# Vision transformer with random-feature attention, routed experts, softmax attention and gated experts

A Trainium2 kernel in raw Bass, and a series of changes to it. Each change is traced through the code, then its result is given.

The kernel runs eight images, 512 tokens in four tiles of 128, through a patch embedding, random-feature attention, 32 routed experts, softmax attention and a second mixture of experts. Each engine has its own queue, and named semaphores order the queues against one another. Normalised tokens lie in `xn`, 256 columns per tile, and TensorE transposes them in two 128-column chunks into `ps`, which ScalarE copies to `xnT`. For the routed experts, Pool gathers 128-row tiles from the DRAM copy `xn_rows` into the four-slot ring `x_rows`, TensorE transposes and multiplies them, and Pool scatters `y_rows` to `y_picks`. VectorE adds every stage's result into `h`, which SP stores to `out` at the end.

## The inputs

The reference program's inputs, by name, type and shape:

~~~text
x: float32 [8, 3, 128, 128]
L0_tok_W: float32 [192, 768]
L0_tok_b: float32 [192]
L0_attn_w_inp: float32 [1, 192, 576]
L0_attn_b_inp: float32 [576]
L0_attn_w_out: float32 [1, 192, 192]
L0_attn_b_out: float32 [192]
L0_attn_omega: float32 [16, 16]
L0_ffn_Wg: float32 [192, 4]
L0_ffn_bg: float32 [4]
L0_ffn_Wge: float32 [4, 192, 8]
L0_ffn_bge: float32 [4, 8]
L0_ffn_W1: float32 [32, 192, 768]
L0_ffn_b1: float32 [32, 768]
L0_ffn_W2: float32 [32, 768, 192]
L0_ffn_b2: float32 [32, 192]
L1_attn_Wq: float32 [192, 192]
L1_attn_bq: float32 [192]
L1_attn_Wk: float32 [192, 192]
L1_attn_bk: float32 [192]
L1_attn_Wv: float32 [192, 192]
L1_attn_bv: float32 [192]
L1_attn_Wo: float32 [192, 192]
L1_attn_bo: float32 [192]
L1_ffn_gate_weight: float32 [8, 192]
L1_ffn_gate_bias: float32 [8]
L1_ffn_w1: float32 [8, 128, 192]
L1_ffn_w2: float32 [8, 192, 128]
L1_ffn_w3: float32 [8, 128, 192]
L1_ffn_sw1: float32 [128, 192]
L1_ffn_sw2: float32 [192, 128]
L1_ffn_sw3: float32 [128, 192]
~~~

## The kernel

This version passes the check below. Parts that the changes do not touch are left out, as marked.

~~~python
import math
from contextlib import ExitStack, nullcontext
import numpy as np
import concourse.bass as bass
from concourse import mybir
F32 = mybir.dt.float32
I32 = mybir.dt.int32
U32 = mybir.dt.uint32
F16 = mybir.dt.float16
ALU = mybir.AluOpType
ACT = mybir.ActivationFunctionType
X = mybir.AxisListType.X
P = 128
NIMG, NCH, IMG, PATCH = 8, 3, 128, 16
SIDE = IMG // PATCH
SEQ = SIDE * SIDE
TOK = NIMG * SEQ
NT = TOK // P
IPT = P // SEQ
D = 192
DA, DB = P, D - P
PD = NCH * PATCH * PATCH
KP = PD // P
H, HD = 12, 16
HPAD = 32
HG = P // HPAD
HB = H // HG
NPAIR = H // 2
VW = HD + 1
LN_EPS = 1e-5
RFM_EPS = 1e-6
G, EG = 4, 8
NE = G * EG
HID = 768
KH = HID // P
PICKS = 4
NOV = (TOK * PICKS) // P - 1
XW = D + DB
RING = 4
STEPS = 8
ROUNDS = NE // STEPS
OV_ROUNDS = -(-NOV // STEPS)
OVPAD = (OV_ROUNDS + 1) * STEPS
IDS_AHEAD = 4
HOT_AHEAD = 5
E1, INTER = 8, 128
N1 = E1 + 1
BIG = 1.0e30
BANK = 512
CONST = {}
# ... lines 51 to 56 left out
NCONST = _at
def shape_constants():
    c = np.zeros((P, NCONST), np.float32)
    def put(name, a):
        c[:, CONST[name][0]:CONST[name][1]] = a
# ... lines 62 to 84 left out
def columns(w, twice=False):
    out = np.zeros((P, 2, w.shape[1]), np.float32)
    out[:, 0], out[0:DB, 1] = w[0:DA], w[DA:D]
    if twice:
        out[DB:P, 1] = w[DA:D]
    return out
def rows_of(v):
    return np.broadcast_to(v[None, :], (P, v.shape[0]))
def by_parity(v):
    return np.repeat(v.reshape(NPAIR, 2, HD).transpose(1, 0, 2).reshape(2, D // 2), SEQ, axis=0)
def packed(*parts):
    return np.ascontiguousarray(np.concatenate([np.asarray(a, np.float32).reshape(a.shape[0], -1) for a in parts], axis=1))
# ... lines 97 to 127 left out
def vit_tower(nc, dram, consts, out, dbg=None):
    es = ExitStack()
    with es:
        def sb(name, shape, dt=F32):
            return es.enter_context(nc.sbuf_tensor(name, shape, dt))
        def sem(name):
            return es.enter_context(nc.semaphore(name))
        xn_rows = nc.dram_tensor("xn_rows", (TOK, XW), F32).ap()
        y_picks = nc.dram_tensor("y_picks", (PICKS * TOK, D), F32).ap()
        cst = sb("cst", [P, NCONST])
        def const(name, rows=P, cols=None):
            a, b = CONST[name]
            return cst[0:rows, a:(b if cols is None else a + cols)]
# ... lines 141 to 145 left out
        def views(tile, *shapes):
            out, at = [], 0
            for shape in shapes:
                n = math.prod(shape)
                v = tile[:, at:at + n]
                out.append(v.rearrange("p (a b) -> p a b", a=shape[0]) if len(shape) == 2 else v)
                at += n
            return out
# ... lines 154 to 168 left out
        stats = sb("stats", [P, NT, 6])
        mv = sb("mv", [P, NT, 2])
        rstd = sb("rstd", [P, NT, 1])
        xn = sb("xn", [P, NT, XW])
        xnT = sb("xnT", [P, 2, TOK])
        qk_pad = sb("qk_pad", [P, NT, 2 * H, HPAD])
# ... lines 175 to 216 left out
        w2 = expert_w[:, :, HID + HID // 2:].rearrange("p u (c d) -> p u c d", c=KH)
        x_rows = sb("x_rows", [P, RING, XW])
        after_exp = fexp[:, :, :, :].rearrange("p t h f -> p (t h f)")
        x_rowsT = after_exp[:, 0:4 * P].rearrange("p (b c n) -> p b c n", b=2, c=2)
        y_rows = after_exp[:, 4 * P:4 * P + RING * D].rearrange("p (u n) -> p u n", u=RING)
        hidden = turned[:, :, :].rearrange("p t n -> p (t n)").rearrange("p (b c n) -> p b c n", b=2, c=KH)
        after_probs = probs[:, :, :, :].rearrange("p t h k -> p (t h k)")
        y_back = qk_padT[:, :, :, :].rearrange("p t j n -> p t (j n)").rearrange("p t (k d) -> p t k d", k=PICKS)
        score, biased = sb("score", [P, NT, E1]), sb("biased", [P, NT, E1])
        group_sum, shut = sb("group_sum", [P, NT, G]), sb("shut", [P, NT, G])
        chosen_1 = [pick_e[:, r, 0, :].rearrange("p (t e) -> p t e", t=NT) for r in range(2)]
        score_sum, cw = sb("score_sum", [P, NT]), sb("cw", [P, NT, E1])
        rope_swap = after_probs.rearrange("p (t n) -> p t n", t=NT)
        silu = after_probs[:, 0:2 * TOK].rearrange("p (b n) -> p b n", b=2)
        gated = after_probs[:, 2 * TOK:4 * TOK].rearrange("p (b n) -> p b n", b=2)
        ps = es.enter_context(nc.psum_tensor("ps", [P, 8, BANK], F32))
        x_in_dma = [sem(f"x_in_dma{t}") for t in range(NT)]
        wtok_dma, const_dma, attn0_rows_dma, attn0_dma, attn1_dma = sem("wtok_dma"), sem("const_dma"), sem("attn0_rows_dma"), sem("attn0_dma"), sem("attn1_dma")
        pads_zeroed, rows_zeroed = sem("pads_zeroed"), sem("rows_zeroed")
        embed_mm = sem("embed_mm")
        h_ready, hb_ready = sem("h_ready"), sem("hb_ready")
        moments, deviation = sem("moments"), sem("deviation")
        xn_ready, xnT_mm, xnT_sb = sem("xn_ready"), sem("xnT_mm"), sem("xnT_sb")
        omega_step, omega_sb = sem("omega_step"), sem("omega_sb")
        w_feat_mm, w_feat_sb = sem("w_feat_mm"), sem("w_feat_sb")
        v_mm, v_sb = sem("v_mm"), sem("v_sb")
        qk_mm, feat_centred, qk_pad_ready = sem("qk_mm"), sem("feat_centred"), sem("qk_pad_ready")
        rope_sum = sem("rope_sum")
        qk_padT_mm, qk_padT_sb = sem("qk_padT_mm"), sem("qk_padT_sb")
        scores_mm, scores_read, centred, probs_exp = sem("scores_mm"), sem("scores_read"), sem("centred"), sem("probs_exp")
        probsT_mm, probsT_sb = sem("probsT_mm"), sem("probsT_sb")
        att_mm, att_ready, attT_mm, attT_sb, proj_mm = sem("att_mm"), sem("att_ready"), sem("attT_mm"), sem("attT_sb"), sem("proj_mm")
        route_dma, xn_dma = sem("route_dma"), sem("xn_dma")
        logits_mm, chosen_ready, counts_mm, count_col_mm = sem("logits_mm"), sem("chosen_ready"), sem("counts_mm"), sem("count_col_mm")
        tables_ready, onehot_ready, ids_mm, ids_sb = sem("tables_ready"), sem("onehot_ready"), sem("ids_mm"), sem("ids_sb")
        pool_may = sem("pool_may")
        gates_centred, gates_exp, comb_ready = sem("gates_centred"), sem("gates_exp"), sem("comb_ready")
# ... lines 254 to 268 left out
        def number_of_ov_tiles(engine):
            engine.wait_ge(tile_info_ready, TILE_INFO)
            return engine.value_load(ov_tiles[0:1, 0:1], min_val=0, max_val=NOV)
        def where_tile(engine, tiles, ov_round, step):
            if ov_round is None or (isinstance(ov_round, int) and ov_round * STEPS + step < 0):
                return nullcontext()
            return engine.If(tiles > ov_round * STEPS + step)
        def is_overflow(ov_round, step):
            return ov_round is not None and not (isinstance(ov_round, int) and ov_round * STEPS + step < 0)
        def expert_of(engine, i, ov_round, step):
            if not is_overflow(ov_round, step):
                return i * STEPS + step
            return engine.value_load(tile_expert[0:1, bass.ds(ov_round * STEPS + step, 1)], min_val=0, max_val=NE - 1)
# ... lines 282 to 294 left out
        def _(sp):
# ... lines 296 to 302 left out
            def load_expert(e, u, done):
                sp.dma_start(expert_w[:, u, :], dram["experts"][bass.ds(e, 1), :, :].rearrange("a p n -> (a p) n")).then_inc(done, 16)
            for u in range(RING):
                load_expert(u, u, w_dma[u])
            sp.dma_start(ffn1[:, :], dram["ffn1_in"]).then_inc(ffn_dma, 16)
            sp.wait_ge(xn_ready, 2 * NT)
            sp.dma_start(xn_rows.rearrange("(t p) d -> p t d", p=P), xn[:, :, :]).then_inc(xn_dma, 16)
            def feed(i, ov_round, first, tiles):
                for u in range(STEPS):
                    with where_tile(sp, tiles, ov_round, u):
                        with where_tile(sp, tiles, ov_round, u + RING):
                            sp.wait_ge(down_mm, i * STEPS + u + 1)
                            load_expert(expert_of(sp, i, ov_round, u + RING), u % RING, w_dma[u % RING])
# ... lines 316 to 318 left out
            y_tok = y_picks[0:PICKS * TOK, :].rearrange("(k t p) d -> t p k d", k=PICKS, p=P)
            for t in range(NT):
                sp.dma_start(y_back[:, t], y_tok[t]).then_inc(y_back_dma[t], 16)
            sp.wait_ge(summed, N1)
            sp.dma_start(out.rearrange("(t i) s d -> (i s) t d", t=NT), h[:, :, :]).then_inc(out_dma, 16)
            sp.wait_ge(out_dma, 16)
        @block.gpsimd
        def _(pool):
            pool.memset(qk_pad[:, :, :, HD:HPAD], 0.0).then_inc(pads_zeroed, 1)
            pool.memset(v_bd[:, :, :, :], 0.0).then_inc(pads_zeroed, 1)
            pool.memset(att[:, :, D:XW], 0.0).then_inc(pads_zeroed, 1)
            pool.memset(xn[:, :, D + 1:XW], 0.0).then_inc(pads_zeroed, 1)
            pool.memset(xn[:, :, D:D + 1], 1.0).then_inc(pads_zeroed, 1)
            pool.wait_ge(pads_zeroed, 5)
            for par in range(2):
                pool.memset(v_bd[par * SEQ:(par + 1) * SEQ, :, :, par * VW + HD:par * VW + HD + 1], 1.0).then_inc(pads_zeroed, 1)
            pool.wait_ge(pads_zeroed, PADS)
            pool.wait_ge(const_dma, 16)
            pool.memset(x_rows[:, :, :], 0.0).then_inc(rows_zeroed, 1)
            pool.tensor_copy(place16[:, :], const("place")).then_inc(tables_ready, 1)
            pool.tensor_copy(row_codes[:, :, :, 0], const("token").unsqueeze(2).to_broadcast([P, NT, NE])).then_inc(tables_ready, 1)
            pool.wait_ge(attn0_rows_dma, 16)
            for a in range(2):
                if a == 1:
                    pool.wait_ge(attn1_dma, 16)
                    h_round = 2
                else:
                    h_round = 0
                for t in range(NT):
                    pool.wait_ge(h_ready, h_round * NT + t + 1)
                    pool.tensor_tensor(hb[:, t], h[:, t], bo[a][:, :], ALU.add).then_inc(hb_ready, 1)
                if a == 0:
                    def gather(i, u, first=False):
                        tile, x_u = i * STEPS + u, u % RING
                        pool.wait_ge(ids_sb, tile + 1)
                        if not (first and u < RING):
                            pool.wait_ge(rowsT_mm, tile - RING + 1)
                        pool.sem_inc(pool_may, 1)
                        pool.indirect_dma_start(out=x_rows[:, x_u, :], out_offset=None, in_=xn_rows,
                                                in_offset=bass.IndirectOffsetOnAxis(ap=row_ids[:, u % STEPS, 0:1], axis=0),
                                                bounds_check=TOK - 1, oob_is_err=False).then_inc(x_dma[x_u], 16)
                    def send(i, ov_round, first, tiles):
                        for u in range(STEPS):
                            with where_tile(pool, tiles, ov_round, u):
                                with where_tile(pool, tiles, ov_round, u + IDS_AHEAD):
                                    gather(i, u + IDS_AHEAD)
                                pool.wait_ge(y_ready, i * STEPS + u + 1)
                                pool.sem_inc(pool_may, 1)
                                pool.indirect_dma_start(out=y_picks, out_offset=bass.IndirectOffsetOnAxis(ap=row_ids[:, u, 1:2], axis=0),
                                                        in_=y_rows[:, u % RING, :], in_offset=None,
                                                        bounds_check=PICKS * TOK - 1, oob_is_err=False).then_inc(y_dma[u % RING], 16)
                    pool.wait_ge(rows_zeroed, 1)
                    pool.wait_ge(xn_dma, 16)
                    for u in range(IDS_AHEAD):
                        gather(0, u, True)
                    rounds(pool, send)
                else:
                    for t in range(NT):
                        pool.wait_ge(qk_biased, t + 1)
                        pool.tensor_tensor(fexp[:, t].rearrange("p h f -> p (h f)").rearrange("p (m n) -> p m n", m=2),
                                           turned[:, t].rearrange("p (m n) -> p m n", m=2),
                                           const("rope_cos").unsqueeze(1).to_broadcast([P, 2, D]), ALU.mult).then_inc(rope_cos_part, 1)
        @block.scalar
        def _(act):
            act.dma_start(wtokT[:, :, :].rearrange("p k e -> p (k e)"), dram["tok_w"]).then_inc(wtok_dma, 16)
            act.dma_start(cst[:, :], consts).then_inc(const_dma, 16)
            act.wait_ge(const_dma, 16)
            def turned_tokens(r):
                act.wait_ge(moments, (r + 1) * NT)
                act.activation(rstd[:, :, 0], mv[:, :, 1], ACT.Sqrt, bias=const("ln_eps")).then_inc(deviation, 1)
                for t in range(NT):
                    act.wait_ge(xnT_mm, r * NT + t + 1)
                    act.copy(xnT[:, :, t * P:(t + 1) * P], ps[:, TOKENS_BANK[r > 0][t], 0:2 * P].rearrange("p (c n) -> p c n", c=2)).then_inc(xnT_sb, 1)
# ... lines 392 to 397 left out
            def features(t):
                act.wait_ge(feat_centred, t + 1)
                act.activation(qk_pad[:, t, :, 0:HD], turned[:, t].rearrange("p (h f) -> p h f", f=HD), ACT.Exp).then_inc(qk_pad_ready, 1)
            def features_turned(t):
                act.wait_ge(qk_padT_mm, t + 1)
                bank = TURN_BANK[0][t]
                act.activation(qk_padT[:, t].rearrange("p (b j) n -> p b (j n)", b=2), ps[:, bank:bank + 2, 0:HB * P], ACT.Identity,
                               bias=const("rfm_eps")).then_inc(qk_padT_sb, 1)
            def values_out(a):
                for g in range(2):
                    act.wait_ge(v_mm, 2 * a + g + 1)
                    for q in range(2):
                        rows = slice(q * SEQ, (q + 1) * SEQ)
                        act.copy(v_bd[rows, 4 * g:4 * g + 4, :, q * VW:q * VW + HD],
                                 ps[rows, 6 + g, 0:2 * D].rearrange("p (b j d) -> p b j d", b=4, d=HD)).then_inc(v_sb, 1)
            def attention_out(a):
                for t in range(NT):
                    act.wait_ge(attT_mm, NT * a + t + 1)
                    act.copy(attT[:, t], ps[:, 2 * t + 1, 0:2 * P].rearrange("p (c n) -> p c n", c=2)).then_inc(attT_sb, 1)
            act.wait_ge(pads_zeroed, PADS)
            features(0)
            features(1)
# ... lines 420 to 466 left out
            def silus(n, u, first=False):
                act.wait_ge(up1_mm, n + 1)
                if not first:
                    act.wait_ge(gated_ready, n - 1)
                act.activation(silu[:, u, :], ps[:, 2 * u, :], ACT.Silu).then_inc(silu_done, 1)
# ... lines 472 to 478 left out
        def _(pe):
# ... lines 480 to 493 left out
            def turn_tokens(r):
                for t in range(NT):
                    pe.wait_ge(xn_ready, r * NT + t + 1)
                    for c in range(2):
                        last = nc.tensor.transpose(ps[:, TOKENS_BANK[r > 0][t], c * P:(c + 1) * P], xn[:, t, c * P:(c + 1) * P], ident)
                    last.then_inc(xnT_mm, 1)
            v_bank = {0: 6, 1: 7}
            def values_dst(b, q):
                return ps[q * SEQ:(q + 1) * SEQ, v_bank[b // 4], (b % 4) * (D // 2):(b % 4 + 1) * (D // 2)]
            def values_main(w):
                for b in range(NIMG):
                    for q in range(2):
                        nc.tensor.matmul(values_dst(b, q), xnT[:, 0, b * SEQ:(b + 1) * SEQ], w[:, 0, q], start=(b % 4 == 0), stop=False, skip_group_check=True)
            def values_with_bias_row(wv):
                w = wv.rearrange("p c (j q d) -> p c q j d", q=2, d=HD)
                values_main(w)
                rows = slice(0, DB + 1)
                for b in range(NIMG):
                    for q in range(2):
                        last = nc.tensor.matmul(values_dst(b, q), xnT[rows, 1, b * SEQ:(b + 1) * SEQ], w[rows, 1, q], start=False, stop=True, skip_group_check=True)
                last.then_inc(v_mm, 2)
            def values(wv):
                w = wv.rearrange("p c (j q d) -> p c q j d", q=2, d=HD)
                values_main(w)
                for k in range(NIMG // 2):
                    for b in (k, k + 4):
                        rows = slice(b // 4 * DB, (b // 4 + 1) * DB)
                        for q in range(2):
                            last = nc.tensor.matmul(values_dst(b, q), xnT[rows, 1, b * SEQ:(b + 1) * SEQ], w[rows, 1, q], start=False, stop=True, skip_group_check=True)
                last.then_inc(v_mm, 2)
            def attention_out(a):
                for t in range(NT):
                    pe.wait_ge(att_ready, NT * a + t + 1)
                    for c in range(2):
                        last = nc.tensor.transpose(ps[:, 2 * t + 1, c * P:(c + 1) * P], att[:, t, c * P:(c + 1) * P], ident)
                    last.then_inc(attT_mm, 1)
                for t in range(NT):
                    pe.wait_ge(attT_sb, NT * a + t + 1)
                    for c in range(2):
                        last = nc.tensor.matmul(ps[:, 2 * t, 0:D], attT[:, t, c, :], wo[a][:, c, :], start=(c == 0), stop=(c == 1))
                    last.then_inc(proj_mm, 1)
            def turn_heads(a, t):
                for j in range(2 * HB):
                    last = nc.tensor.transpose(ps[:, TURN_BANK[a][t] + j // HB, (j % HB) * P:(j % HB + 1) * P],
                                               qk_pad[:, t].rearrange("p h f -> p (h f)")[:, j * P:(j + 1) * P], ident)
                last.then_inc(qk_padT_mm, 1)
            def scores_by_key(t):
                for j in range(HB):
                    for b in range(IPT):
                        for i in range(HG):
                            rows, cols, half = slice(i * HPAD, i * HPAD + HD), slice(b * SEQ, (b + 1) * SEQ), slice(i % 2 * SEQ, (i % 2 + 1) * SEQ)
                            last = nc.tensor.matmul(ps[half, 2 * t + i // 2, (j * IPT + b) * SEQ:(j * IPT + b + 1) * SEQ],
                                                    qk_padT[rows, t, HB + j, cols], qk_padT[rows, t, j, cols], start=True, stop=True)
                last.then_inc(scores_mm, 1)
            def attention_0():
                pe.wait_ge(w_feat_sb, 4)
                rows = slice(0, DB + 1)
                for t in range(NT):
                    pe.wait_ge(xnT_sb, t + 1)
                    nc.tensor.matmul(ps[:, t, 0:2 * D + 2 * H], xnT[:, 0, t * P:(t + 1) * P], w_feat[:, 0, :], start=True, stop=False)
                    nc.tensor.matmul(ps[:, t, 0:2 * D + 2 * H], xnT[rows, 1, t * P:(t + 1) * P], w_feat[rows, 1, :], start=False, stop=True).then_inc(qk_mm, 1)
                values_with_bias_row(wv0)
                pe.wait_ge(qk_pad_ready, 1)
                turn_heads(0, 0)
                pe.wait_ge(qk_pad_ready, 2)
                pe.wait_ge(v_sb, 4)
                turn_heads(0, 1)
                pe.wait_ge(qk_padT_sb, 1)
                pe.wait_ge(feat_centred, 2)
                scores_by_key(0)
                pe.wait_ge(qk_pad_ready, 3)
                turn_heads(0, 2)
                pe.wait_ge(qk_pad_ready, 4)
                pe.wait_ge(qk_padT_sb, 2)
                turn_heads(0, 3)
                scores_by_key(1)
                pe.wait_ge(qk_padT_sb, 3)
                scores_by_key(2)
                pe.wait_ge(qk_padT_sb, 4)
                scores_by_key(3)
                for t in range(NT):
                    pe.wait_ge(scores_read, t + 1)
                    for b in range(IPT):
                        for g in range(2):
                            for j in range(HB):
                                pair = 2 * j + g
                                last = nc.tensor.matmul(ps[b * SEQ:(b + 1) * SEQ, 2 * t, pair * 2 * VW:(pair + 1) * 2 * VW],
                                                        probsT[:, t, g * HB + j, b * SEQ:(b + 1) * SEQ], v_bd[:, IPT * t + b, pair, :], start=True, stop=True)
                    last.then_inc(att_mm, 1)
                attention_out(0)
# ... lines 584 to 606 left out
                for t in range(NT):
                    pe.wait_ge(scores_read, NT * a + (3 if t < 2 else 4))
                    if a == 1:
                        pe.wait_ge(probs_exp, t + 1)
                    for j in range(NPAIR):
                        last = nc.tensor.transpose(ps[:, 2 * t + j // 3, (j % 3) * P:(j % 3 + 1) * P],
                                                   probs[:, t, 2 * j:2 * j + 2, :].rearrange("p h k -> p (h k)"), ident)
                    last.then_inc(probsT_mm, 1)
                pe.wait_ge(v_sb, 4 * (a + 1))
                for t in range(NT):
                    pe.wait_ge(probsT_sb, t + 1)
                    for b in range(IPT):
                        for j in range(NPAIR):
                            last = nc.tensor.matmul(ps[b * SEQ:(b + 1) * SEQ, 2 * t, j * 2 * VW:(j + 1) * 2 * VW],
                                                    probsT[:, t, j, b * SEQ:(b + 1) * SEQ], v_bd[:, IPT * t + b, j, :], start=True, stop=True)
                    last.then_inc(att_mm, 1)
                attention_out(a)
            pe.wait_ge(const_dma, 16)
            pe.wait_ge(pads_zeroed, PADS)
            pe.wait_ge(w_feat_sb, 4)
            turn_tokens(0)
            attention_0()
            turn_tokens(1)
            pe.wait_ge(route_dma, 32)
            for t in range(NT):
                pe.wait_ge(xnT_sb, NT + t + 1)
                nc.tensor.matmul(ps[:, t, 0:G + NE], xnT[:, 0, t * P:(t + 1) * P], wroute[:, 0, :], start=True, stop=False)
            for t in range(NT):
                rows = slice(t % 2 * DB, (t % 2 + 1) * DB)
                last = nc.tensor.matmul(ps[:, t, 0:G + NE], xnT[rows, 1, t * P:(t + 1) * P], wroute[rows, 1, :], start=False, stop=True)
            last.then_inc(logits_mm, 1)
            pe.wait_ge(chosen_ready, 1)
            seen = ps[:, 7, 0:(NT + 1) * NE].rearrange("p (t e) -> p t e", e=NE)
            nc.tensor.matmul(seen[:, 0:NT], const("before"), chosen[:, :, :], start=True, stop=False)
            nc.tensor.matmul(seen[:, NT], const("ones"), chosen[:, NT - 1, :], start=False, stop=False)
            for later in range(1, NT + 1):
                n = min(NT + 1 - later, NT - 1)
# ... lines 644 to 657 left out
            def rows_in(i, u):
                b, x_u = u % 2, u % RING
                pe.wait_ge(x_dma[x_u], 16 * (i * (STEPS // RING) + u // RING + 1))
                for c in range(2):
                    last = nc.tensor.transpose(ps[:, b, c * P:(c + 1) * P], x_rows[:, x_u, c * P:(c + 1) * P], ident)
                last.then_inc(rowsT_mm, 1)
            def up_in(i, u):
# ... lines 665 to 734 left out
            def gate_out(t):
                return ps[:, 4 + 2 * (t % 2), t // 2 * E1:(t // 2 + 1) * E1]
# ... lines 737 to 753 left out
            def down1(n, u, first=False):
                pe.wait_ge(gated_ready, n + 1)
                if not first:
                    pe.wait_ge(summed, n - 1)
                w = w2T[:, n]
                for t in range(NT):
                    last = nc.tensor.matmul(ps[:, 6 - 2 * u + t // 2, (t % 2) * D:(t % 2 + 1) * D], gated[:, u, t * P:(t + 1) * P], w, start=True, stop=True)
                last.then_inc(down1_mm, 1)
# ... lines 762 to 768 left out
                up1(2 * i + 1, 1)
                down1(2 * i, 0)
                up1(2 * i + 2, 0)
                down1(2 * i + 1, 1)
            down1(N1 - 1, 0)
        @block.vector
        def _(dve):
            steps = [0]
            def step(ins):
                steps[0] += 1
                ins.then_inc(dve_step, 1)
                return steps[0]
            def after(n):
                dve.wait_ge(dve_step, n)
            def layer_norm(r):
                dve.wait_ge(deviation, r + 1)
                after(step(dve.reciprocal(rstd[:, :, 0], rstd[:, :, 0])))
                for t in range(NT):
                    ins = dve.tensor_scalar(xn[:, t, 0:D], h[:, t], mv[:, t, 0:1], rstd[:, t], ALU.subtract, ALU.mult)
                    if r == 0:
                        ins.then_inc(xn_ready, 1)
                        continue
                    dve.tensor_scalar(xn[:, t, D:XW], h[:, t, DA:D], mv[:, t, 0:1], rstd[:, t], ALU.subtract, ALU.mult).then_inc(xn_ready, 1)
            def token_moments(r, t):
                dve.wait_ge(h_ready, r * NT + t + 1)
                after(step(dve.bn_stats(stats[:, t], h[:, t])))
                dve.bn_aggr(mv[:, t], stats[:, t]).then_inc(moments, 1)
            def values_out(a):
                for g in range(2):
                    dve.wait_ge(v_mm, 2 * a + g + 1)
                    for q in range(2):
                        rows = slice(q * SEQ, (q + 1) * SEQ)
                        dve.tensor_tensor(v_bd[rows, 4 * g:4 * g + 4, :, q * VW:q * VW + HD],
                                          ps[rows, 6 + g, 0:2 * D].rearrange("p (b j d) -> p b j d", b=4, d=HD),
                                          bv1[rows, :].rearrange("p (j d) -> p j d", d=HD).unsqueeze(1).to_broadcast([SEQ, 4, NPAIR, HD]),
                                          ALU.add).then_inc(v_sb, 1)
            def attention(a):
                for t in range(NT):
                    dve.wait_ge(scores_mm, NT * a + t + 1)
                    src = ps[:, 4 * (t % 2):4 * (t % 2) + 4, 0:HB * SEQ].rearrange("p i (j k) -> p i j k", j=HB)
# ... lines 809 to 812 left out
                    after(step(dve.tensor_reduce(rowmax[:, t], probs[:, t], X, ALU.max)))
                    dve.tensor_tensor(probs[:, t], probs[:, t], rowmax[:, t].unsqueeze(2).to_broadcast([P, H, SEQ]), ALU.subtract).then_inc(centred, 1)
                attention_out(a)
            def attention_out(a):
                for t in range(NT):
                    dve.wait_ge(att_mm, NT * a + t + 1)
                    o = ps[:, 2 * t, 0:H * VW].rearrange("p (h c) -> p h c", c=VW)
                    if a == 0:
                        after(step(dve.tensor_scalar(rden[:, t], o[:, :, HD], RFM_EPS * HD, None, ALU.add)))
                        after(step(dve.reciprocal(rden[:, t], rden[:, t])))
                    else:
                        after(step(dve.reciprocal(rden[:, t], o[:, :, HD])))
                    dve.tensor_tensor(att[:, t, 0:D].rearrange("p (h c) -> p h c", c=HD), o[:, :, 0:HD],
                                      rden[:, t].unsqueeze(2).to_broadcast([P, H, HD]), ALU.mult).then_inc(att_ready, 1)
                for t in range(NT):
                    dve.wait_ge(proj_mm, NT * a + t + 1)
                    dve.wait_ge(hb_ready, NT * a + t + 1)
                    dve.tensor_tensor(h[:, t], ps[:, 2 * t, 0:D], hb[:, t], ALU.add).then_inc(h_ready, 1)
                    token_moments(2 * a + 1, t)
            dve.wait_ge(const_dma, 16)
            dve.wait_ge(attn0_rows_dma, 16)
            dve.tensor_scalar(omega_bd[:, 0:P], omega_raw, float(HD) ** -0.25, None, ALU.mult).then_inc(omega_sb, 1)
            dve.wait_ge(omega_sb, 1)
            dve.tensor_reduce(omega_bd[:, P:], omega_bd[:, 0:P].rearrange("p (h f) -> p h f", f=HD), X, ALU.add).then_inc(omega_step, 1)
            dve.wait_ge(omega_step, 1)
            dve.tensor_scalar(omega_bd[:, P:], omega_bd[:, P:], 0.5, None, ALU.mult).then_inc(omega_sb, 1)
            for t in range(NT):
                dve.wait_ge(embed_mm, t + 1)
# ... lines 841 to 843 left out
            for t in range(NT):
# ... lines 845 to 850 left out
                dve.tensor_tensor(turned[:, t].rearrange("p (h f) -> p h f", f=HD), s,
                                  foff[:, t].unsqueeze(2).to_broadcast([P, 2 * H, HD]), ALU.subtract).then_inc(feat_centred, 1)
            for t in range(NT):
                dve.wait_ge(scores_mm, t + 1)
                dve.tensor_tensor(probsT[:, t].rearrange("p (g j) (b q) -> p g (j b) q", g=2, b=IPT),
                                  ps[:, 2 * t:2 * t + 2, 0:HB * IPT * SEQ].rearrange("p g (m q) -> p g m q", q=SEQ),
                                  const("causal").unsqueeze(1).unsqueeze(1).to_broadcast([P, 2, HB * IPT, SEQ]), ALU.mult).then_inc(scores_read, 1)
            attention_out(0)
            layer_norm(1)
# ... lines 860 to 865 left out
            def top2(jobs):
                def each(ins):
                    after([step(ins(*job)) for job in jobs][-1])
                for r in range(2):
                    src = (lambda v, rest: rest) if r else (lambda v, rest: v)
# ... lines 871 to 873 left out
                    each(lambda v, hot, work, rest, best, at, n: dve.tensor_tensor(
                        work, work, const("earlier")[:, EG - n:EG].unsqueeze(1).to_broadcast(list(work.shape)), ALU.mult))
                    each(lambda v, hot, work, rest, best, at, n: dve.tensor_reduce(at, work, X, ALU.max))
                    each(lambda v, hot, work, rest, best, at, n: dve.tensor_tensor(
                        hot[r], work, at.unsqueeze(2).to_broadcast(list(work.shape)), ALU.is_equal))
                    if r == 0:
                        each(lambda v, hot, work, rest, best, at, n: dve.scalar_tensor_tensor(
                            out=rest, in0=hot[0], scalar=-BIG, in1=v, op0=ALU.mult, op1=ALU.add))
            def group_job(values):
                return (values, [pick_g[:, r] for r in range(2)], work_g[:, :, :], rest_g[:, :, :],
                        [best[:, r, 0:NT] for r in range(2)], first_of[:, 0:NT], G)
# ... lines 885 to 890 left out
            def by_expert(x):
                return x.rearrange("p t g -> p (t g)").unsqueeze(2).to_broadcast([P, NT * G, EG])
            dve.tensor_tensor(chosen[:, :, :].rearrange(by_group, g=G), sel_e[:, :, :], by_expert(sel_g[:, :, :]), ALU.mult).then_inc(chosen_ready, 1)
            dve.tensor_tensor(gates[:, 1, :], best[:, 1, :], best[:, 0, :], ALU.subtract).then_inc(gates_centred, 1)
            dve.wait_ge(tables_ready, 2)
            codes = row_codes[:, :, :, 1].rearrange(by_group, g=G)
            after(step(dve.scalar_tensor_tensor(out=work_e[:, :, :].rearrange("p (t g) e -> p t (g e)", t=NT), in0=pick_e[:, 1], scalar=float(TOK),
                                                in1=const("y_row").unsqueeze(2).to_broadcast([P, NT, NE]), op0=ALU.mult, op1=ALU.add)))
            codes_done = step(dve.scalar_tensor_tensor(out=codes, in0=by_expert(pick_g[:, 1]), scalar=float(2 * TOK), in1=work_e[:, :, :], op0=ALU.mult, op1=ALU.add))
            step(dve.memset(extra[:, 0:1], 0.0))
            dve.wait_ge(counts_mm, 1)
            count, place = ps[:, 7, NT * NE:(NT + 1) * NE], ps[:, 7, 0:NT * NE].rearrange("p (t e) -> p t e", t=NT)
            after(step(dve.scalar_tensor_tensor(out=home_place[:, :, :], in0=place, scalar=1.0, in1=chosen[:, :, :], op0=ALU.add, op1=ALU.mult)))
            after(codes_done)
            def mark(i, step_, ov_round=None):
# ... lines 906 to 910 left out
                if is_overflow(ov_round, step_):
                    ins = dve.scalar_tensor_tensor(out=onehot[:, b], in0=ov_place[:, :, one].to_broadcast([P, NT, P]),
                                                   scalar=const("ov_first")[:, bass.ds(ov_round * STEPS + step_, 1)], in1=where, op0=ALU.subtract, op1=ALU.is_equal)
                else:
                    ins = dve.tensor_tensor(onehot[:, b], home_place[:, :, one].to_broadcast([P, NT, P]), where, ALU.is_equal)
                ins.then_inc(onehot_ready, 1)
            def ids_out(i, step_, first=False):
                tile = i * STEPS + step_
                dve.wait_ge(ids_mm, tile + 1)
                if not (first and step_ < STEPS):
                    dve.wait_ge(y_dma[step_ % RING], 16 * (i * (STEPS // RING) + step_ // RING - 1))
                dve.tensor_tensor(row_ids[:, step_ % STEPS, :], ps[:, step_ % 2, 2 * P:2 * P + 2], const("no_row"), ALU.add).then_inc(ids_sb, 1)
            def rows_out(u):
                dve.tensor_copy(x_rowsT[:, u % 2], ps[:, u % 2, 0:2 * P].rearrange("p (c n) -> p c n", c=2)).then_inc(rowsT_sb, 1)
# ... lines 925 to 929 left out
            def extra_tiles(dst, src):
                after(step(dve.tensor_scalar(dst, src, float(P), None, ALU.is_gt)))
                for m in range(2, NT):
                    ins = dve.scalar_tensor_tensor(out=dst, in0=src, scalar=float(m * P), in1=dst, op0=ALU.is_gt, op1=ALU.add)
                    if m < NT - 1:
                        after(step(ins))
                return ins
            dve.wait_ge(count_col_mm, 1)
            extra_tiles(extra_col[:, :], ps[0:NE, 6, 0:1]).then_inc(extra_col_ready, 1)
            dve.wait_ge(rowsT_mm, 1)
            rows_out(0)
            after(step(extra_tiles(extra[:, 1:1 + NE], count)))
            after(step(dve.tensor_tensor_scan(extra_sum[:, :], const("ones", P, 1 + NE), extra[:, :], 0.0, ALU.mult, ALU.add)))
            dve.wait_ge(rowsT_mm, 2)
            rows_out(1)
# ... lines 945 to 950 left out
            dve.scalar_tensor_tensor(out=ov_onehot[:, :], in0=const("index", NE), scalar=extra_end[:, 0:1], in1=ov_from[:, :],
                                     op0=ALU.is_lt, op1=ALU.mult).then_inc(ov_onehot_ready, 1)
            def ov_places():
                after(step(dve.tensor_scalar(ov_shift[:, :], extra_sum[:, 0:NE], float(P), float(P), ALU.mult, ALU.subtract)))
                after(step(dve.tensor_tensor(ov_place[:, :, :], home_place[:, :, :], ov_shift[:, :].unsqueeze(1).to_broadcast([P, NT, NE]), ALU.add)))
                after(step(dve.tensor_tensor(ov_place[:, :, :], ov_place[:, :, :], chosen[:, :, :], ALU.mult)))
            def pick_weights():
                dve.wait_ge(gates_exp, 1)
                after(step(dve.tensor_scalar(gate_sum[:, :], gates[:, 1, :], 1.0, None, ALU.add)))
                after(step(dve.reciprocal(gates[:, 0, :], gate_sum[:, :])))
                after(step(dve.tensor_tensor(gates[:, 1, :], gates[:, 1, :], gates[:, 0, :], ALU.mult)))
                after(step(dve.tensor_tensor(pick_gates[:, :, :, :].rearrange("p (a b) t g -> p a b (t g)", a=2),
                                             pick_g[:, :, :, :].rearrange("p a t g -> p a (t g)").unsqueeze(2).to_broadcast([P, 2, 2, NT * G]),
                                             gates[:, :, NT:].unsqueeze(1).to_broadcast([P, 2, 2, NT * G]), ALU.mult)))
                after(step(dve.tensor_reduce(pick_w[:, :], pick_gates[:, :, :, :].rearrange("p k t g -> p (k t) g"), X, ALU.add)))
                w = pick_w[:, :].rearrange("p (a b t) -> p a b t", a=2, b=2)
                step(dve.tensor_tensor(w, w, gates[:, :, 0:NT].unsqueeze(2).to_broadcast([P, 2, 2, NT]), ALU.mult))
            def combine_weights():
                for r in range(2):
                    step(dve.tensor_tensor(group_gate[:, r], pick_g[:, r], gates[:, r, 0:NT].unsqueeze(2).to_broadcast([P, NT, G]), ALU.mult))
                work = [work_e[:, :, :], rest_e[:, :, :]]
                for r in range(2):
                    n = step(dve.tensor_tensor(work[r], hot_e[r], gates[:, r, NT:].unsqueeze(2).to_broadcast([P, NT * G, EG]), ALU.mult))
                after(n)
                step(dve.tensor_tensor(group_gate[:, 0], group_gate[:, 0], group_gate[:, 1], ALU.add))
                after(step(dve.tensor_tensor(work[0], work[0], work[1], ALU.add)))
                dve.tensor_tensor(comb[:, :, :].rearrange(by_group, g=G), work[0], by_expert(group_gate[:, 0]), ALU.mult).then_inc(comb_ready, 1)
            def results(i, ov_round, first, tiles):
                for u in range(STEPS):
# ... lines 980 to 1000 left out
            for pair in range(0, NT, 2):
                dve.wait_ge(y_back_dma[pair], 16)
                dve.wait_ge(y_back_dma[pair + 1], 16)
                for k in range(PICKS):
                    for t in (pair, pair + 1):
                        ins = dve.scalar_tensor_tensor(out=(h if k == PICKS - 1 else hb)[:, t], in0=y_back[:, t, k],
                                                       scalar=pick_w[:, k * NT + t:k * NT + t + 1], in1=hb[:, t], op0=ALU.mult, op1=ALU.add)
                        if k == PICKS - 1:
                            ins.then_inc(h_ready, 1)
                        else:
                            n = step(ins)
# ... lines 1012 to 1050 left out
            def gate_product(n, u, first=False):
                dve.wait_ge(silu_done, n + 1)
                if not first:
                    dve.wait_ge(down1_mm, n - 1)
                dve.tensor_tensor(gated[:, u, :], silu[:, u, :], ps[:, 2 * u + 1, :], ALU.mult).then_inc(gated_ready, 1)
            def add_expert(n, u):
                dve.wait_ge(down1_mm, n + 1)
                dve.wait_ge(summed, n)
                for t in range(NT):
                    ins = dve.scalar_tensor_tensor(out=h[:, t], in0=ps[:, 6 - 2 * u + t // 2, (t % 2) * D:(t % 2 + 1) * D],
                                                   scalar=cw[:, t, bass.ds(n - 1, 1)], in1=h[:, t], op0=ALU.mult, op1=ALU.add)
                ins.then_inc(summed, 1)
            gate_product(0, 0, True)
            gate_product(1, 1, True)
            dve.wait_ge(down1_mm, 1)
            dve.wait_ge(h_ready, LAST_H * NT)
            for g in range(2):
                hg = h[:, 2 * g:2 * g + 2, :]
                ins = dve.tensor_tensor(hg, ps[:, 6 + g, 0:2 * D].rearrange("p (t d) -> p t d", t=2), hg, ALU.add)
            ins.then_inc(summed, 1)
            gate_product(2, 0)
            add_expert(1, 1)
# ... lines 1073 to 1078 left out
TILE_INFO = 2
PADS = 7
TURN_BANK = ((4, 6, 4, 6), (4, 0, 2, 4))
TOKENS_BANK = ((4, 5, 6, 7), (1, 3, 5, 7))
LAST_H = 4
def kernel(**inputs):
# ... lines 1085 to 1088 left out
    dram = {name[3:]: nc.dram_tensor(name, a.shape, F32, kind="ExternalInput").ap() for name, a in arrays.items()}
    arrays["shape_constants"] = shape_constants()
    consts = nc.dram_tensor("shape_constants", (P, NCONST), F32, kind="ExternalInput").ap()
    out = nc.dram_tensor("out", (NIMG, SEQ, D), F32, kind="ExternalOutput").ap()
# ... lines 1093 to 1095 left out
~~~

## The check

Each version is built for the chip and then run in the instruction-level simulator with its race detector on. The run must end, and the outputs must be finite and agree with the reference within bounds. A version can fail by a data race (a PSUM bank conflict among them), a semaphore race, a deadlock, NaN or inf, wrong values, a read of memory that it has not written, or a refusal by the build. The simulator fills memory that was never written with NaN and refuses most reads of bytes that still belong to an earlier tile.

## Change 1, to the kernel above

~~~diff
--- before.py
+++ after.py
@@ -232,7 +232,7 @@
         ps = es.enter_context(nc.psum_tensor("ps", [P, 8, BANK], F32))
         x_in_dma = [sem(f"x_in_dma{t}") for t in range(NT)]
         wtok_dma, const_dma, attn0_rows_dma, attn0_dma, attn1_dma = sem("wtok_dma"), sem("const_dma"), sem("attn0_rows_dma"), sem("attn0_dma"), sem("attn1_dma")
-        pads_zeroed, rows_zeroed = sem("pads_zeroed"), sem("rows_zeroed")
+        pads_zeroed = sem("pads_zeroed")
         embed_mm = sem("embed_mm")
         h_ready, hb_ready = sem("h_ready"), sem("hb_ready")
         moments, deviation = sem("moments"), sem("deviation")
@@ -334,7 +334,6 @@
                 pool.memset(v_bd[par * SEQ:(par + 1) * SEQ, :, :, par * VW + HD:par * VW + HD + 1], 1.0).then_inc(pads_zeroed, 1)
             pool.wait_ge(pads_zeroed, PADS)
             pool.wait_ge(const_dma, 16)
-            pool.memset(x_rows[:, :, :], 0.0).then_inc(rows_zeroed, 1)
             pool.tensor_copy(place16[:, :], const("place")).then_inc(tables_ready, 1)
             pool.tensor_copy(row_codes[:, :, :, 0], const("token").unsqueeze(2).to_broadcast([P, NT, NE])).then_inc(tables_ready, 1)
             pool.wait_ge(attn0_rows_dma, 16)
@@ -367,7 +366,6 @@
                                 pool.indirect_dma_start(out=y_picks, out_offset=bass.IndirectOffsetOnAxis(ap=row_ids[:, u, 1:2], axis=0),
                                                         in_=y_rows[:, u % RING, :], in_offset=None,
                                                         bounds_check=PICKS * TOK - 1, oob_is_err=False).then_inc(y_dma[u % RING], 16)
-                    pool.wait_ge(rows_zeroed, 1)
                     pool.wait_ge(xn_dma, 16)
                     for u in range(IDS_AHEAD):
                         gather(0, u, True)
~~~

The change removes the Pool memset that zeroes `x_rows`, together with the semaphore `rows_zeroed` and the wait on it before the first gathers. Two things are to be checked: whether every row of `x_rows` that `rows_in` transposes has been written by then, and whether rows for which `row_ids` holds an out-of-range index leave the results for the real tokens unaffected.

`gather` fills slot `x_u` of `x_rows` by an indirect DMA with `bounds_check=TOK - 1, oob_is_err=False`, so a row whose index exceeds 511 is skipped and its 256 floats stay as they were. There are 512 × 4 = 2048 picks for 32 home tiles of 128 rows, 4096 places, so at least half the places carry no token and an average expert fills 64 rows. The memset that wrote all four slots whole is gone, so the first four gathers, one per slot, leave their skipped rows unwritten. `rows_in` waits for 16 on `x_dma[x_u]`, which counts the finished DMA and not the rows it wrote. It then transposes all 128 rows in two chunks, and the NaN of the skipped rows enters `ps`.

`send` scatters `y_rows` under `bounds_check=PICKS * TOK - 1`, so a row with an out-of-range index reaches no row of `y_picks`. That drop stands behind the transpose. In the check the skipped rows are NaN in `ps`.

Verdict: it produces NaN or inf.

Result: the version produced NaN or inf.

~~~text
NonfiniteError: ps has 13568 nan elements, 41.40625%
~~~

## Change 2, to the kernel above

~~~diff
--- before.py
+++ after.py
@@ -367,7 +367,6 @@
                                 pool.indirect_dma_start(out=y_picks, out_offset=bass.IndirectOffsetOnAxis(ap=row_ids[:, u, 1:2], axis=0),
                                                         in_=y_rows[:, u % RING, :], in_offset=None,
                                                         bounds_check=PICKS * TOK - 1, oob_is_err=False).then_inc(y_dma[u % RING], 16)
-                    pool.wait_ge(rows_zeroed, 1)
                     pool.wait_ge(xn_dma, 16)
                     for u in range(IDS_AHEAD):
                         gather(0, u, True)
~~~

The change removes the Pool queue's wait on `rows_zeroed` before the first gathers and keeps the memset of `x_rows` that increments it. Two things are to be checked: whether the memset of `x_rows` is complete before the first `gather` writes there, and whether the chain from `tables_ready` through `onehot_ready`, `ids_mm` and `ids_sb` orders the gathers behind it.

Pool issues `pool.memset(x_rows[:, :, :], 0.0)` and behind it two `tensor_copy` instructions, into `place16` and `row_codes`, each adding 1 to `tables_ready`. The Trainium skill's GPSIMD Engine Reference states that a core starts an instruction once its share of the one before is finished, and that an instruction completes when all eight cores are done. A `tables_ready` of 2 therefore means that every core has finished its 16 partitions of the memset.

VectorE runs `dve.wait_ge(tables_ready, 2)` ahead of the definitions, and so of every call, of `mark` and `ids_out`. `mark` raises `onehot_ready`; `ids_out` waits for `ids_mm` at `tile + 1`, writes `row_ids` and adds 1 to `ids_sb`. `gather(0, u, True)` opens with `pool.wait_ge(ids_sb, tile + 1)`, a wait for 1 to 4. Each of those increments belongs to a VectorE instruction behind the wait for 2, so no DMA into `x_rows` is issued until the memset is complete. `rows_in` waits for that DMA's 16 on `x_dma[x_u]` and so reads behind both writes.

Verdict: it passes the check.

Result: the version passed the check.

## Change 3, to the kernel above

~~~diff
--- before.py
+++ after.py
@@ -622,7 +622,6 @@
                     last.then_inc(att_mm, 1)
                 attention_out(a)
             pe.wait_ge(const_dma, 16)
-            pe.wait_ge(pads_zeroed, PADS)
             pe.wait_ge(w_feat_sb, 4)
             turn_tokens(0)
             attention_0()
~~~

The change removes the TensorE queue's wait on `pads_zeroed` ahead of `turn_tokens(0)`. Two things are to be checked: whether the padding of `qk_pad`, `v_bd` and `att` is ordered before its TensorE reads by other waits, and whether the memsets of `xn[:, :, D:XW]` are ordered before `turn_tokens(0)` transposes those columns.

ScalarE runs `act.wait_ge(pads_zeroed, PADS)`, a count of 7 reached by five memsets and the two writes of 1.0 in the `par` loop, and only then `features(0)`, which raises `qk_pad_ready`. TensorE waits for `qk_pad_ready` at 1 before `turn_heads(0, 0)` reads `qk_pad`, and its reads of `v_bd` and `att` stand further down that queue. These three buffers are ordered through ScalarE.

`turn_tokens(0)` stands ahead of `attention_0()`, where that wait lies. For c = 1 it transposes columns 128 to 255 of `xn`. Pool's memsets write columns 193 to 255 and column 192, and signal on `pads_zeroed`. The waits printed in front of the transpose are `const_dma`, which counts the load of `cst`, `w_feat_sb`, which guards `w_feat`, and `xn_ready`, which counts VectorE's write of `xn[:, t, 0:D]`, columns 0 to 191. None of them counts Pool's memsets. TensorE's read of columns 193 to 255 is unordered against Pool's memset: a data race, in which `xnT` can take old bytes.

Verdict: it fails with a data race.

Result: the version failed with a data race.

~~~text
RaceCondition: Single-core race (core 0)
READ(xn) without proper synchronization with prior op WRITE(xn) which is Pool instruction #8, but this READ is only synchronized with Pool instructions through #4.
Prior Instruction I-605 :  PL Memset out=[dt.float32@xn_set+193:[[1024, 128], [256, 4], [1, 63]]] mode=Const constant=0  update:S[pads_zeroed]++1
Current Instruction I-2431 :  PE Matmult out=[dt.float32@ps_set+2176:[[4096, 128], [1, 128]]] in=[dt.float32@cst_set:[[1084, 128], [1, 128]], dt.float32@xn_set+128:[[1024, 128], [1, 128]]] start_tensor_calc=True stop_tensor_calc=True is_transpose=True tile_size=(128, 128) tile_position=(0, 0)  update:S[xnT_mm]++1
~~~

## Change 4, to the kernel above

~~~diff
--- before.py
+++ after.py
@@ -784,10 +784,7 @@
                 dve.wait_ge(deviation, r + 1)
                 after(step(dve.reciprocal(rstd[:, :, 0], rstd[:, :, 0])))
                 for t in range(NT):
-                    ins = dve.tensor_scalar(xn[:, t, 0:D], h[:, t], mv[:, t, 0:1], rstd[:, t], ALU.subtract, ALU.mult)
-                    if r == 0:
-                        ins.then_inc(xn_ready, 1)
-                        continue
+                    dve.tensor_scalar(xn[:, t, 0:D], h[:, t], mv[:, t, 0:1], rstd[:, t], ALU.subtract, ALU.mult)
                     dve.tensor_scalar(xn[:, t, D:XW], h[:, t, DA:D], mv[:, t, 0:1], rstd[:, t], ALU.subtract, ALU.mult).then_inc(xn_ready, 1)
             def token_moments(r, t):
                 dve.wait_ge(h_ready, r * NT + t + 1)
~~~

The change makes `layer_norm` write `xn[:, t, D:XW]` in round 0 as well, with `xn_ready` incremented by that second write in every round. Two things are to be checked: whether row `DB` of the second chunk of `xnT` still holds what `attention_0` and `values_with_bias_row` multiply by the bias, and whether the Pool memsets of `xn[:, :, D:XW]` are ordered against the VectorE writes there.

Column `D` = 192 of `xn` is column 64 of the second 128-column chunk, so the transpose puts it in row 64 = `DB` of `xnT[:, 1]`. `attention_0` and `values_with_bias_row` take `rows = slice(0, DB + 1)`, 65 rows, and the last must be the 1.0 that Pool's memset of `xn[:, :, D:D + 1]` supplies. The new write puts the normalised `h[:, t, DA]` there, so wherever it lands last the bias is scaled by a feature.

Pool's memsets of columns 193 to 255 and of column 192 signal on `pads_zeroed`. TensorE waits for 7 ahead of `turn_tokens(0)`, which itself consumes the `xn_ready` that `layer_norm` raises, and ScalarE waits for 7 ahead of `features(0)`. Those waits hold back readers downstream. VectorE's `layer_norm(0)` waits for `deviation` at 1, ScalarE's square root over `mv`, and for its own `dve_step`. Its write of columns 192 to 255 is thus unordered against Pool's memset of 193 to 255. This write race is met as soon as the write runs, before the wrong bias can reach an output.

Verdict: it fails with a data race.

Result: the version failed with a data race.

~~~text
RaceCondition: Single-core race (core 0)
WRITE(xn) without proper synchronization with prior op WRITE(xn) which is Pool instruction #8, but this WRITE is only synchronized with Pool instructions through #4.
Prior Instruction I-605 :  PL Memset out=[dt.float32@xn_set+193:[[1024, 128], [256, 4], [1, 63]]] mode=Const constant=0  update:S[pads_zeroed]++1
Current Instruction I-5442 : DVE TensorScalarPtr out=[dt.float32@xn_set+192:[[1024, 128], [1, 64]]] in=[dt.float32@h_set+128:[[768, 128], [1, 64]], dt.float32@mv_set:[[8, 128], [1, 1]], dt.float32@rstd_set:[[4, 128], [1, 1]]] op0=AluOpType.subtract reverse0=False op1=AluOpType.mult reverse1=False apply_transpose=False is_tensor_scalar_addr=False is_scalar_tensor_tensor=False is_tensor_tensor_scan=False negate_second_output=False  update:S[xn_ready]++1
~~~
